# Single output staging tile with one store semaphore, and the step loop split between unrolled and rolled steps shifted by one

A Trainium2 kernel in raw Bass, reviewed for correctness before it was run.

## The reference

~~~python
import numpy as np
import jax
import jax.numpy as jnp
def _softmax(x, axis=-1):
    return jax.nn.softmax(x, axis=axis)
def _gelu(x):
    return jax.nn.gelu(x, approximate=True)
def _silu(x):
    return jax.nn.silu(x)
def _sigmoid(x):
    return jax.nn.sigmoid(x)
def _layernorm(x, axis=-1, eps=1e-05):
    m = jnp.mean(x, axis=axis, keepdims=True)
    v = jnp.var(x, axis=axis, keepdims=True)
    return (x - m) / jnp.sqrt(v + eps)
def _scatter_add(tgt, idx, src, axis=0):
    return tgt.at[idx].add(src)
def _segment_sum(src, seg, n):
    return jax.ops.segment_sum(src, seg, n)
kernel_name = 'mk_adaln_d1_jaxref_r8_9651f8'
def setup_inputs(seed: int=0):
    np.random.seed(seed)
    _w = jnp.asarray
    def _L0_attn_setup():
        import jax, jax.numpy as jnp
        import numpy as np
        D_MODEL = 128
        N_HEADS = 16
        HEAD_DIM = D_MODEL // N_HEADS
        EPS_ATTN = 1e-06
        EPS_LN = 1e-05
        def layer_norm(x, gamma, beta):
            mu = jnp.mean(x, axis=-1, keepdims=True)
            var = jnp.var(x, axis=-1, keepdims=True)
            return (x - mu) * jax.lax.rsqrt(var + EPS_LN) * gamma + beta
        def linear_attention(x, Wq, bq, Wk, bk, Wv, bv, Wo, bo):
            N, L, _ = x.shape
            H, Dh = (N_HEADS, HEAD_DIM)
            Q = (x @ Wq + bq).reshape(N, L, H, Dh)
            K = (x @ Wk + bk).reshape(N, L, H, Dh)
            V = (x @ Wv + bv).reshape(N, L, H, Dh)
            Q = jax.nn.elu(Q) + 1.0
            K = jax.nn.elu(K) + 1.0
            KV = jnp.einsum('nshd,nshm->nhmd', K, V)
            Ksum = K.sum(axis=1)
            Z = 1.0 / (jnp.einsum('nlhd,nhd->nlh', Q, Ksum) + EPS_ATTN)
            out = jnp.einsum('nlhd,nhmd,nlh->nlhm', Q, KV, Z)
            out = out.reshape(N, L, H * Dh)
            return out @ Wo + bo
        key = jax.random.key(seed)
        ks = jax.random.split(key, 16)
        s = 1.0 / np.sqrt(D_MODEL)
        inp = {'x': jax.random.normal(ks[0], (4, 512, D_MODEL), dtype=jnp.float32), 'Wq': jax.random.normal(ks[1], (D_MODEL, D_MODEL), dtype=jnp.float32) * s, 'bq': jnp.zeros((D_MODEL,), jnp.float32), 'Wk': jax.random.normal(ks[2], (D_MODEL, D_MODEL), dtype=jnp.float32) * s, 'bk': jnp.zeros((D_MODEL,), jnp.float32), 'Wv': jax.random.normal(ks[3], (D_MODEL, D_MODEL), dtype=jnp.float32) * s, 'bv': jnp.zeros((D_MODEL,), jnp.float32), 'Wo': jax.random.normal(ks[4], (D_MODEL, D_MODEL), dtype=jnp.float32) * s, 'bo': jnp.zeros((D_MODEL,), jnp.float32), 'W1': jax.random.normal(ks[5], (D_MODEL, 4 * D_MODEL), dtype=jnp.float32) * s, 'b1': jnp.zeros((4 * D_MODEL,), jnp.float32), 'W2': jax.random.normal(ks[6], (4 * D_MODEL, D_MODEL), dtype=jnp.float32) * (0.5 * s), 'b2': jnp.zeros((D_MODEL,), jnp.float32), 'g1': jnp.ones((D_MODEL,), jnp.float32), 'beta1': jnp.zeros((D_MODEL,), jnp.float32), 'g2': jnp.ones((D_MODEL,), jnp.float32), 'beta2': jnp.zeros((D_MODEL,), jnp.float32)}
        return inp
    _L0_attn_in = _L0_attn_setup()
    def _L0_ffn_setup():
        import jax, jax.numpy as jnp
        import numpy as np
        DIM = 128
        def _reference_tuple_inner(x, W_r, W_k, W_v, mu_r, mu_k):
            B, T, C = x.shape
            x_prev = jnp.concatenate([jnp.zeros((B, 1, C), x.dtype), x[:, :-1, :]], axis=1)
            xr = mu_r * x + (1.0 - mu_r) * x_prev
            xk = mu_k * x + (1.0 - mu_k) * x_prev
            r = jax.nn.sigmoid(jnp.einsum('btc,dc->btd', xr, W_r))
            k = jnp.einsum('btc,dc->btd', xk, W_k)
            k_act = jnp.square(jax.nn.relu(k))
            out = r * jnp.einsum('btc,dc->btd', k_act, W_v)
            new_state = x[:, -1, :]
            return (out, new_state)
        key = jax.random.key(seed)
        ks = jax.random.split(key, 6)
        B, T, C = (8, 256, DIM)
        x = jax.random.normal(ks[0], (B, T, C), dtype=jnp.float32)
        s = 1.0 / np.sqrt(C)
        W_r = jax.random.uniform(ks[1], (C, C), jnp.float32, -s, s)
        W_k = jax.random.uniform(ks[2], (C, C), jnp.float32, -s, s)
        W_v = jax.random.uniform(ks[3], (C, C), jnp.float32, -s, s)
        mu_r = jax.random.uniform(ks[4], (C,), jnp.float32)
        mu_k = jax.random.uniform(ks[5], (C,), jnp.float32)
        return {'x': x, 'W_r': W_r, 'W_k': W_k, 'W_v': W_v, 'mu_r': mu_r, 'mu_k': mu_k}
    _L0_ffn_in = _L0_ffn_setup()
    _L0_c = _w((lambda *s: np.random.randn(*s).astype(np.float32) * 0.05)(16, 128))
    _L0_wmod = _w((lambda *s: np.random.randn(*s).astype(np.float32) * 0.05)(128, 6 * 128) * 128 ** (-0.5))
    _d = {'L0_attn_x': _L0_attn_in['x'], 'L0_attn_Wq': _L0_attn_in['Wq'], 'L0_attn_bq': _L0_attn_in['bq'], 'L0_attn_Wk': _L0_attn_in['Wk'], 'L0_attn_bk': _L0_attn_in['bk'], 'L0_attn_Wv': _L0_attn_in['Wv'], 'L0_attn_bv': _L0_attn_in['bv'], 'L0_attn_Wo': _L0_attn_in['Wo'], 'L0_attn_bo': _L0_attn_in['bo'], 'L0_attn_W1': _L0_attn_in['W1'], 'L0_attn_b1': _L0_attn_in['b1'], 'L0_attn_W2': _L0_attn_in['W2'], 'L0_attn_b2': _L0_attn_in['b2'], 'L0_attn_g1': _L0_attn_in['g1'], 'L0_attn_beta1': _L0_attn_in['beta1'], 'L0_attn_g2': _L0_attn_in['g2'], 'L0_attn_beta2': _L0_attn_in['beta2'], 'L0_ffn_W_r': _L0_ffn_in['W_r'], 'L0_ffn_W_k': _L0_ffn_in['W_k'], 'L0_ffn_W_v': _L0_ffn_in['W_v'], 'L0_ffn_mu_r': _L0_ffn_in['mu_r'], 'L0_ffn_mu_k': _L0_ffn_in['mu_k'], 'L0_c': _L0_c, 'L0_wmod': _L0_wmod}
    _x0 = _d['L0_attn_x']
    _d['L0_attn_x'] = jax.random.normal(jax.random.fold_in(jax.random.key(seed), 1), (16, 256, 128), dtype=_x0.dtype)
    del _x0
    return _d
def reference(L0_attn_x, L0_attn_Wq, L0_attn_bq, L0_attn_Wk, L0_attn_bk, L0_attn_Wv, L0_attn_bv, L0_attn_Wo, L0_attn_bo, L0_attn_W1, L0_attn_b1, L0_attn_W2, L0_attn_b2, L0_attn_g1, L0_attn_beta1, L0_attn_g2, L0_attn_beta2, L0_ffn_W_r, L0_ffn_W_k, L0_ffn_W_v, L0_ffn_mu_r, L0_ffn_mu_k, L0_c, L0_wmod):
    def _L0_attn_ref(x, Wq, bq, Wk, bk, Wv, bv, Wo, bo, W1, b1, W2, b2, g1, beta1, g2, beta2):
        import jax, jax.numpy as jnp
        import numpy as np
        D_MODEL = 128
        N_HEADS = 16
        HEAD_DIM = D_MODEL // N_HEADS
        EPS_ATTN = 1e-06
        EPS_LN = 1e-05
        def layer_norm(x, gamma, beta):
            mu = jnp.mean(x, axis=-1, keepdims=True)
            var = jnp.var(x, axis=-1, keepdims=True)
            return (x - mu) * jax.lax.rsqrt(var + EPS_LN) * gamma + beta
        def linear_attention(x, Wq, bq, Wk, bk, Wv, bv, Wo, bo):
            N, L, _ = x.shape
            H, Dh = (N_HEADS, HEAD_DIM)
            Q = (x @ Wq + bq).reshape(N, L, H, Dh)
            K = (x @ Wk + bk).reshape(N, L, H, Dh)
            V = (x @ Wv + bv).reshape(N, L, H, Dh)
            Q = jax.nn.elu(Q) + 1.0
            K = jax.nn.elu(K) + 1.0
            KV = jnp.einsum('nshd,nshm->nhmd', K, V)
            Ksum = K.sum(axis=1)
            Z = 1.0 / (jnp.einsum('nlhd,nhd->nlh', Q, Ksum) + EPS_ATTN)
            out = jnp.einsum('nlhd,nhmd,nlh->nlhm', Q, KV, Z)
            out = out.reshape(N, L, H * Dh)
            return out @ Wo + bo
        x = x + linear_attention(x, Wq, bq, Wk, bk, Wv, bv, Wo, bo)
        x = layer_norm(x, g1, beta1)
        y = jax.nn.relu(x @ W1 + b1) @ W2 + b2
        return layer_norm(x + y, g2, beta2)
    def _L0_ffn_ref(x, W_r, W_k, W_v, mu_r, mu_k):
        import jax, jax.numpy as jnp
        import numpy as np
        DIM = 128
        def _reference_tuple_inner(x, W_r, W_k, W_v, mu_r, mu_k):
            B, T, C = x.shape
            x_prev = jnp.concatenate([jnp.zeros((B, 1, C), x.dtype), x[:, :-1, :]], axis=1)
            xr = mu_r * x + (1.0 - mu_r) * x_prev
            xk = mu_k * x + (1.0 - mu_k) * x_prev
            r = jax.nn.sigmoid(jnp.einsum('btc,dc->btd', xr, W_r))
            k = jnp.einsum('btc,dc->btd', xk, W_k)
            k_act = jnp.square(jax.nn.relu(k))
            out = r * jnp.einsum('btc,dc->btd', k_act, W_v)
            new_state = x[:, -1, :]
            return (out, new_state)
        return _reference_tuple_inner(x, W_r, W_k, W_v, mu_r, mu_k)[0]
    x = L0_attn_x
    mod = (_silu(L0_c) @ L0_wmod).reshape(L0_c.shape[0], 6, 1, -1)
    sa, ca, ga, sb, cb, gb = (mod[:, 0], mod[:, 1], mod[:, 2], mod[:, 3], mod[:, 4], mod[:, 5])
    ga = (2 * (ga >= 0) - 1) * jnp.maximum(jnp.abs(ga), 0.25)
    gb = (2 * (gb >= 0) - 1) * jnp.maximum(jnp.abs(gb), 0.25)
    h = _layernorm(x, axis=-1) * (1 + ca) + sa
    x = x + ga * _L0_attn_ref(h, L0_attn_Wq, L0_attn_bq, L0_attn_Wk, L0_attn_bk, L0_attn_Wv, L0_attn_bv, L0_attn_Wo, L0_attn_bo, L0_attn_W1, L0_attn_b1, L0_attn_W2, L0_attn_b2, L0_attn_g1, L0_attn_beta1, L0_attn_g2, L0_attn_beta2)
    h = _layernorm(x, axis=-1) * (1 + cb) + sb
    x = x + gb * _L0_ffn_ref(h, L0_ffn_W_r, L0_ffn_W_k, L0_ffn_W_v, L0_ffn_mu_r, L0_ffn_mu_k)
    return x
_drawn_inputs = setup_inputs
def setup_inputs(seed=0):
    import zlib
    import numpy as np
    out = dict(_drawn_inputs(seed))
    spreads = {'L0_attn_bq': (0.0, 0.8),
     'L0_attn_bk': (0.0, 0.8),
     'L0_attn_bv': (0.0, 0.352),
     'L0_attn_bo': (0.0, 0.343),
     'L0_attn_b1': (0.0, 0.601),
     'L0_attn_b2': (0.0, 0.404),
     'L0_attn_g1': (1.0, 0.2),
     'L0_attn_beta1': (0.0, 0.385),
     'L0_attn_g2': (1.0, 0.2),
     'L0_attn_beta2': (0.0, 0.312)}
    factors = {'L0_attn_Wq': 8.0,
     'L0_attn_Wk': 7.658,
     'L0_attn_Wv': 3.552,
     'L0_ffn_W_r': 8.0,
     'L0_ffn_W_k': 3.05,
     'L0_ffn_W_v': 2.807,
     'L0_ffn_mu_r': 8.0,
     'L0_ffn_mu_k': 4.788}
    for name, (base, spread) in spreads.items():
        noise = np.random.default_rng([zlib.crc32(name.encode()), seed]).standard_normal(out[name].shape)
        drawn = base * np.exp(spread * noise) if base else spread * noise
        out[name] = jnp.asarray(drawn.astype(out[name].dtype))
    for name, factor in factors.items():
        out[name] = (out[name] * factor).astype(out[name].dtype)
    return out
~~~

## The kernel before

This version passed the check below.

~~~python
from contextlib import ExitStack
import numpy as np
import concourse.bass as bass
from concourse import mybir
F32 = mybir.dt.float32
BF16 = mybir.dt.bfloat16
ALU = mybir.AluOpType
ACT = mybir.ActivationFunctionType
S, L, D = 16, 256, 128
NC = L // 128
H, DH = 16, 8
FF = 4
EPS_ATTN = 1e-6
EPS_LN = 1e-5
STEPS_DEEP = 4
CA, CB, SA, SB = range(4)
BV_ROW, G_ROW, GB_ROW, GATE_ROW = range(4)
ROWS = ("bq", "g1", "beta1", "b1", "mu_r", "mu_k")
def build(nc, a, out, scratch):
    with ExitStack() as ctx:
        def sb(name, shape, dt=F32):
            return ctx.enter_context(nc.sbuf_tensor(name, shape, dt))
        def sem(name):
            return ctx.enter_context(nc.semaphore(name))
        banks = [ctx.enter_context(nc.psum_tensor(f"bank{i}", [128, 512], F32)) for i in range(8)]
        wq, wk, wv, wo = (sb(n, [128, D]) for n in ("wq", "wk", "wv", "wo"))
        w1 = sb("w1", [128, FF * 128])
        w2 = sb("w2", [128, FF, D])
        wmod = sb("wmod", [128, 6 * D])
        mix_w = sb("mix_w", [128, 3, D])
        mix_wT = sb("mix_wT", [128, 3 * D])
        ident = sb("ident", [128, 128])
        ones = sb("ones", [128, 1])
        headmask = sb("headmask", [128, H, DH])
        power = sb("power", [128, NC])
        eps = sb("eps", [128, NC])
        ones3 = sb("ones3", [3, L], BF16)
        neg1 = sb("neg1", [128, 1])
        c_in = sb("c_in", [S, D])
        tanh_c = sb("tanh_c", [128, S])
        silu2 = sb("silu2", [128, S])
        siluT = sb("siluT", [128, S])
        modT = sb("modT", [128, 4 * S])
        vec_rows = sb("vec_rows", [8, 128])
        vec_cols = sb("vec_cols", [128, 8])
        row_in = sb("row_in", [S, 3, D])
        gate_sign = sb("gate_sign", [S, 2, D])
        gate_pos = sb("gate_pos", [S, 2, D])
        gate_size = sb("gate_size", [S, 2, D])
        gates = sb("gates", [S, 2, D])
        mod_rows = sb("mod_rows", [S, 4, D])
        bias3 = sb("bias3", [3, 4, D])
        part_hi = sb("part_hi", [3, 4, D], BF16)
        part_mid = sb("part_mid", [3, 4, D], BF16)
        part_lo = sb("part_lo", [3, 4, D], BF16)
        rest1 = sb("rest1", [3, 4, D])
        rest2 = sb("rest2", [3, 4, D])
        pick1 = sb("pick1", [3, 4, D])
        pick2 = sb("pick2", [3, 4, D])
        bias_parts = sb("bias_parts", [3, 4, D], BF16)
        x_all = sb("x_all", [128, S * NC, D])
        bv_row = [sb(f"bv_row{p}", [128, D]) for p in range(2)]
        gm_rows = [sb(f"gm_rows{p}", [128, 3, D]) for p in range(2)]
        n1 = [sb(f"n1_{p}", [128, NC, D]) for p in range(2)]
        hT = [sb(f"hT{p}", [128, L]) for p in range(2)]
        exp_k = sb("exp_k", [128, NC, D])
        k_sb = sb("k_sb", [128, NC, D])
        exp_q = sb("exp_q", [128, L])
        qT = sb("qT", [128, L])
        a_sb = sb("a_sb", [128, D + 1])
        wv_mod = sb("wv_mod", [128, D])
        ksum = a_sb[:, D:D + 1]
        kv_raw = sb("kv_raw", [128, D])
        kvs = sb("kvs", [128, D + H])
        den = sb("den", [128, NC, H])
        rden = sb("rden", [128, NC, H])
        att = sb("att", [128, NC, D])
        attT = sb("attT", [128, L])
        ny = sb("ny", [128, NC, D])
        x1T = sb("x1T", [128, L])
        hid = sb("hid", [128, FF, L])
        z1 = sb("z1", [128, NC, D])
        xb = sb("xb", [128, NC, D])
        x2 = [sb(f"x2_{p}", [128, NC, D]) for p in range(2)]
        n3 = sb("n3", [128, NC, D])
        h2T = sb("h2T", [128, 1 + L])
        diff = sb("diff", [128, L])
        xrT = sb("xrT", [128, L])
        xkT = sb("xkT", [128, L])
        tanh_r = sb("tanh_r", [128, NC, D])
        relu_k = sb("relu_k", [128, L])
        ksqT = sb("ksqT", [128, L])
        wv_gate = sb("wv_gate", [128, D])
        prod = sb("prod", [128, NC, D])
        out_sb = [sb(f"out_sb{p}", [128, NC, D]) for p in range(2)]
        NORMS = ("n1", "ny", "z", "n3")
        stats = {n: sb(f"stats_{n}", [128, NC, 6]) for n in NORMS}
        mv = {n: sb(f"mv_{n}", [128, NC, 2]) for n in NORMS}
        vare = {n: sb(f"vare_{n}", [128, NC]) for n in NORMS}
        rstd = {n: sb(f"rstd_{n}", [128, NC]) for n in NORMS}
        x_in = [sem(f"x_in{i}") for i in range(4)]
        c_loaded, wmod_loaded, vec_loaded, kq_loaded = map(sem, ("c_loaded", "wmod_loaded", "vec_loaded", "kq_loaded"))
        wvo_loaded, w1_loaded, w2_loaded, mix_loaded = map(sem, ("wvo_loaded", "w1_loaded", "w2_loaded", "mix_loaded"))
        row_loaded, bias_loaded, rows_stored = map(sem, ("row_loaded", "bias_loaded", "rows_stored"))
        bv_in = [sem(f"bv_in{p}") for p in range(2)]
        gm_in = [sem(f"gm_in{p}") for p in range(2)]
        stored = [sem(f"stored{p}") for p in range(2)]
        const_pool, const_dve = sem("const_pool"), sem("const_dve")
        pe_setup, act_setup, dve_setup = sem("pe_setup"), sem("act_setup"), sem("dve_setup")
        parts = sem("parts")
        (hT_mm, u_mm, x1T_mm, v_mm, k_mm, q_mm, attT_mm, w1a_mm, w1b_mm, h2T_mm, y_mm, aks_mm, z_mm, r_mm,
         kk_mm, kv_mm) = map(sem, ("hT_mm u_mm x1T_mm v_mm k_mm q_mm attT_mm w1a_mm w1b_mm h2T_mm y_mm aks_mm "
                                   "z_mm r_mm kk_mm kv_mm").split())
        (hT_ok, x1T_ok, expk_ok, expq_ok, attT_ok, hida_ok, hidb_ok, h2T_ok, a_ok, tanh_ok, reluk_ok) = map(
            sem, "hT_ok x1T_ok expk_ok expq_ok attT_ok hida_ok hidb_ok h2T_ok a_ok tanh_ok reluk_ok".split())
        (n1_ok, ny_ok, n3_ok, k_ok, q_ok, wvm_ok, kvr_ok, den_ok, rden_ok, att_ok, z1_ok, x2_ok, mix_ok,
         prod_ok) = map(sem, ("n1_ok ny_ok n3_ok k_ok q_ok wvm_ok kvr_ok den_ok rden_ok att_ok z1_ok x2_ok mix_ok "
                              "prod_ok").split())
        stats_ok = {n: sem(f"stats_ok_{n}") for n in NORMS}
        mv_ok = {n: sem(f"mv_ok_{n}") for n in NORMS}
        s16_ok, kv_ok, xb_ok, diff_ok, ksq_ok, wvg_ok, out_ok = map(
            sem, "s16_ok kv_ok xb_ok diff_ok ksq_ok wvg_ok out_ok".split())
        vare_ok = {n: sem(f"vare_ok_{n}") for n in NORMS}
        rstd_ok = {n: sem(f"rstd_ok_{n}") for n in NORMS}
        x_dram = a["x"].rearrange("s (c p) d -> p (s c) d", p=128)
        out_dram = out.rearrange("s (c p) d -> s p c d", p=128)
        def chunked(bank):
            return bank[:, 0:NC * D].rearrange("p (c d) -> p c d", c=NC)
        def steps(eng, step):
            for t in range(STEPS_DEEP):
                step(0, t)
            with eng.Fori(STEPS_DEEP // 2, S // 2 - 1) as j:
                for off in range(2):
                    step(j, off)
            for t in range(S - 2, S + STEPS_DEEP):
                step(0, t)
        def live(j, off):
            return not isinstance(j, int) or 0 <= off < S
        def need(eng, signal, count, most=S):
            if isinstance(count, int):
                count = min(count, most)
                if count <= 0:
                    return
            eng.wait_ge(signal, count)
        block = ctx.enter_context(nc.Block())
        @block.sync
        def _(sp):
            sp.dma_start(x_all[:, 0:NC, :], x_dram[:, 0:NC, :]).then_inc(x_in[0], 16)
            sp.dma_start(wmod[:, :], a["wmod"]).then_inc(wmod_loaded, 16)
            sp.dma_start(wk[:, :], a["Wk"]).then_inc(kq_loaded, 16)
            sp.dma_start(wq[:, :], a["Wq"]).then_inc(kq_loaded, 16)
            sp.dma_start(x_all[:, NC:2 * NC, :], x_dram[:, NC:2 * NC, :]).then_inc(x_in[1], 16)
            sp.dma_start(wv[:, :], a["Wv"]).then_inc(wvo_loaded, 16)
            sp.dma_start(wo[:, :], a["Wo"]).then_inc(wvo_loaded, 16)
            sp.dma_start(x_all[:, 2 * NC:4 * NC, :], x_dram[:, 2 * NC:4 * NC, :]).then_inc(x_in[2], 16)
            sp.dma_start(w1[:, :], a["W1"]).then_inc(w1_loaded, 16)
            sp.dma_start(w2[:, :, :], a["W2"].rearrange("(f p) d -> p f d", p=128)).then_inc(w2_loaded, 16)
            for i, name in enumerate(("W_r", "W_k", "W_v")):
                sp.dma_start(mix_w[:, i, :], a[name]).then_inc(mix_loaded, 16)
            sp.dma_start(x_all[:, 4 * NC:, :], x_dram[:, 4 * NC:, :]).then_inc(x_in[3], 16)
            sp.wait_ge(dve_setup, 8)
            sp.dma_start(scratch, mod_rows[:, :, :]).then_inc(rows_stored, 16)
            sp.wait_ge(rows_stored, 16)
            def load_bv(j, off):
                if not live(j, off):
                    return
                s, p = 2 * j + off, off % 2
                need(sp, kvr_ok, s - 1)
                sp.dma_start(bv_row[p][:, :], scratch[bass.ds(s, 1), BV_ROW, :].broadcast_to([128, D])).then_inc(bv_in[p], 16)
            def load_gm(j, off):
                if not live(j, off):
                    return
                s, p = 2 * j + off, off % 2
                need(sp, wvg_ok, s - 1)
                sp.dma_start(gm_rows[p][:, :, :],
                             scratch[bass.ds(s, 1), G_ROW:, :].broadcast_to([128, 3, D])).then_inc(gm_in[p], 16)
            def store(j, off):
                if not live(j, off):
                    return
                s, p = 2 * j + off, off % 2
                need(sp, out_ok, s + 1)
                sp.dma_start(out_dram[bass.ds(s, 1), :, :, :].squeeze(0), out_sb[p][:, :, :]).then_inc(stored[p], 16)
            load_bv(0, 0)
            def step(j, off):
                load_bv(j, off + 1)
                store(j, off - 4)
                load_gm(j, off - 1)
            steps(sp, step)
            for p in range(2):
                sp.wait_ge(stored[p], 16 * (S // 2))
        @block.scalar
        def _(act):
            act.dma_start(c_in[:, :], a["c"]).then_inc(c_loaded, 16)
            for i, name in enumerate(("g1", "beta1", "mu_r", "mu_k")):
                act.dma_start(vec_rows[i:i + 1, :], a[name].rearrange("(a d) -> a d", a=1)).then_inc(vec_loaded, 16)
            act.dma_start(vec_rows[4:8, :], a["b1"].rearrange("(a d) -> a d", d=128)).then_inc(vec_loaded, 16)
            for i, name in enumerate(("bk", "bq", "bo", "b2")):
                act.dma_start(bias3[:, i, :], a[name].rearrange("(a d) -> a d", a=1).broadcast_to([3, D])).then_inc(bias_loaded, 16)
            for i, name in enumerate(("g2", "beta2", "bv")):
                act.dma_start(row_in[:, i, :], a[name].rearrange("(a d) -> a d", a=1).broadcast_to([S, D])).then_inc(row_loaded, 16)
            act.wait_ge(pe_setup, 1)
            nc.scalar.activation(tanh_c[:, :], banks[0][:, 0:S], ACT.Tanh, scale=0.5).then_inc(act_setup, 1)
            act.wait_ge(pe_setup, 2)
            nc.scalar.activation(vec_cols[:, :], banks[5][:, 0:8], ACT.Copy).then_inc(act_setup, 1)
            act.wait_ge(pe_setup, 6)
            nc.scalar.activation(mix_wT[:, :], banks[7][:, 0:3 * D], ACT.Copy).then_inc(act_setup, 1)
            act.wait_ge(act_setup, 2)
            def col(i):
                return vec_cols[:, i:i + 1]
            g1_col, beta1_col = col(0), col(1)
            act.wait_ge(dve_setup, 3)
            def step(j, off):
                t = 2 * j + off
                sa, sb_, sd, sc = t, t - 1, t - 2, t - 3
                if live(j, off):
                    need(act, y_mm, sa - 1)
                    need(act, hT_mm, sa + 1)
                    nc.scalar.activation(hT[off % 2][:, :], banks[0][:, 0:L], ACT.Identity,
                                         scale=modT[:, bass.ds(CA * S + t, 1)],
                                         bias=modT[:, bass.ds(SA * S + t, 1)]).then_inc(hT_ok, 1)
                if live(j, off - 2):
                    need(act, x1T_mm, sd + 1)
                    nc.scalar.activation(x1T[:, :], banks[2][:, 0:L], ACT.Identity, scale=g1_col,
                                         bias=beta1_col).then_inc(x1T_ok, 1)
                if live(j, off):
                    need(act, k_mm, sa + 1)
                    nc.scalar.activation(exp_k[:, :, :], chunked(banks[4]), ACT.Exp, bias=neg1[:, :]).then_inc(expk_ok, 1)
                    need(act, q_mm, sa + 1)
                    nc.scalar.activation(exp_q[:, :], banks[5][:, 0:L], ACT.Exp, bias=neg1[:, :]).then_inc(expq_ok, 1)
                if live(j, off - 1):
                    need(act, attT_mm, sb_ + 1)
                    nc.scalar.activation(attT[:, :], banks[0][:, 0:L], ACT.Copy).then_inc(attT_ok, 1)
                if live(j, off - 2):
                    need(act, w1a_mm, sd + 1)
                    for f in range(FF):
                        if f == 2:
                            need(act, w1b_mm, sd + 1)
                        last = nc.scalar.activation(hid[:, f, :], banks[7 if f < 2 else 6][:, (f % 2) * L:(f % 2 + 1) * L],
                                                    ACT.Relu, bias=col(4 + f))
                        if f % 2:
                            last.then_inc(hidb_ok if f == 3 else hida_ok, 1)
                if live(j, off - 3):
                    need(act, h2T_mm, sc + 1)
                    nc.scalar.activation(h2T[:, 1:1 + L], banks[2][:, 0:L], ACT.Identity,
                                         scale=modT[:, bass.ds(CB * S + sc, 1)],
                                         bias=modT[:, bass.ds(SB * S + sc, 1)]).then_inc(h2T_ok, 1)
                if live(j, off):
                    need(act, aks_mm, sa + 1)
                    nc.scalar.activation(a_sb[:, :], banks[3][:, 0:D + 1], ACT.Copy).then_inc(a_ok, 1)
                if live(j, off - 3):
                    need(act, r_mm, sc + 1)
                    nc.scalar.activation(tanh_r[:, :, :], chunked(banks[5]), ACT.Tanh, scale=0.5).then_inc(tanh_ok, 1)
                    need(act, kk_mm, sc + 1)
                    nc.scalar.activation(relu_k[:, :], banks[7][:, 0:L], ACT.Relu).then_inc(reluk_ok, 1)
            steps(act, step)
        @block.gpsimd
        def _(pool):
            nc.gpsimd.memset(ident[:, :], 0.0).then_inc(const_pool, 1)
            nc.gpsimd.memset(headmask[:, :, :], 1.0).then_inc(const_pool, 1)
            pool.wait_ge(const_pool, 2)
            nc.gpsimd.affine_select(out=ident[:, :], in_=ident[:, :], compare_op=ALU.not_equal, fill=1.0, base=0,
                                    pattern=[[-1, 128]], channel_multiplier=1).then_inc(const_pool, 1)
            nc.gpsimd.affine_select(out=headmask[:, :, :], in_=headmask[:, :, :], compare_op=ALU.is_ge, fill=0.0,
                                    base=0, pattern=[[-DH, H], [0, DH]], channel_multiplier=1).then_inc(const_pool, 1)
            pool.wait_ge(const_pool, 4)
            nc.gpsimd.affine_select(out=headmask[:, :, :], in_=headmask[:, :, :], compare_op=ALU.is_ge, fill=0.0,
                                    base=DH - 1, pattern=[[DH, H], [0, DH]], channel_multiplier=-1).then_inc(const_pool, 1)
            pool.wait_ge(const_pool, 5)
            pool.wait_ge(const_dve, 6)
            def norm_scale(name, count):
                need(pool, mv_ok[name], count)
                nc.gpsimd.tensor_tensor(vare[name][:, :], mv[name][:, :, 1], eps[:, :], ALU.add).then_inc(vare_ok[name], 1)
                need(pool, vare_ok[name], count)
                nc.gpsimd.tensor_tensor(rstd[name][:, :], vare[name][:, :], power[:, :], ALU.pow).then_inc(rstd_ok[name], 1)
            norm_scale("n1", 1)
            def step(j, off):
                t = 2 * j + off
                sa, sb_, sd, sc, se = t, t - 1, t - 2, t - 3, t - 4
                if live(j, off - 4):
                    need(pool, stored[off % 2], 16 * (j + (off - 4) // 2), 16 * S)
                    need(pool, prod_ok, se + 1)
                    nc.gpsimd.tensor_tensor(out_sb[off % 2][:, :, :], x2[off % 2][:, :, :], prod[:, :, :],
                                            ALU.add).then_inc(out_ok, 1)
                if live(j, off - 3):
                    norm_scale("n3", sc + 1)
                if live(j, off + 1):
                    norm_scale("n1", sa + 2)
                if live(j, off - 3):
                    need(pool, h2T_ok, sc + 1)
                    nc.gpsimd.tensor_tensor(diff[:, :], h2T[:, 1:1 + L], h2T[:, 0:L], ALU.subtract).then_inc(diff_ok, 1)
                if live(j, off - 1):
                    norm_scale("ny", sb_ + 1)
                if live(j, off):
                    need(pool, a_ok, sa + 1)
                    nc.gpsimd.tensor_tensor(kvs[:, D:D + H], headmask[:, :, 0], ksum[:, 0:1].broadcast_to([128, H]),
                                            ALU.mult).then_inc(s16_ok, 1)
                if live(j, off - 2):
                    need(pool, x2_ok, sd)
                    need(pool, gm_in[off % 2], 16 * (j + (off - 2) // 2 + 1), 16 * S)
                    nc.gpsimd.tensor_tensor(xb[:, :, :], x_all[:, bass.ds(NC * sd, NC), :],
                                            gm_rows[off % 2][:, GB_ROW - 1:GB_ROW, :].broadcast_to([128, NC, D]),
                                            ALU.add).then_inc(xb_ok, 1)
                if live(j, off):
                    need(pool, kvr_ok, sa + 1)
                    nc.gpsimd.tensor_tensor(kvs[:, 0:D], kv_raw[:, :], headmask[:, :, :].rearrange("p h d -> p (h d)"),
                                            ALU.mult).then_inc(kv_ok, 1)
                if live(j, off - 2):
                    norm_scale("z", sd + 1)
                if live(j, off - 3):
                    need(pool, reluk_ok, sc + 1)
                    nc.gpsimd.tensor_tensor(ksqT[:, :], relu_k[:, :], relu_k[:, :], ALU.mult).then_inc(ksq_ok, 1)
                    nc.gpsimd.tensor_tensor(wv_gate[:, :], mix_wT[:, 2 * D:3 * D], gm_rows[(off - 3) % 2][:, GATE_ROW - 1, :],
                                            ALU.mult).then_inc(wvg_ok, 1)
            pool.wait_ge(act_setup, 3)
            steps(pool, step)
        @block.vector
        def _(dve):
            nc.vector.memset(ones[:, :], 1.0).then_inc(const_dve, 1)
            nc.vector.memset(neg1[:, :], -1.0).then_inc(const_dve, 1)
            nc.vector.memset(ones3[:, :], 1.0).then_inc(const_dve, 1)
            nc.vector.memset(h2T[:, 0:1], 0.0).then_inc(const_dve, 1)
            nc.vector.memset(eps[:, :], EPS_LN).then_inc(const_dve, 1)
            nc.vector.memset(power[:, :], -0.5).then_inc(const_dve, 1)
            def norm_stats(name, source):
                for c in range(NC):
                    last = nc.vector.bn_stats(stats[name][:, c, :], source(c))
                last.then_inc(stats_ok[name], 1)
            def norm_mv(name):
                for c in range(NC):
                    last = nc.vector.bn_aggr(mv[name][:, c, :], stats[name][:, c, :])
                last.then_inc(mv_ok[name], 1)
            def normalise(name, dest, source, count, signal):
                need(dve, rstd_ok[name], count)
                for c in range(NC):
                    last = nc.vector.tensor_scalar(dest[:, c, :], source(c), mv[name][:, c, 0:1], rstd[name][:, c:c + 1],
                                                   ALU.subtract, ALU.mult)
                last.then_inc(signal, 1)
            def x_chunk(j, off):
                return lambda c: x_all[:, bass.ds(NC * (2 * j + off) + c, 1), :].squeeze(1)
            dve.wait_ge(x_in[0], 16)
            norm_stats("n1", x_chunk(0, 0))
            dve.wait_ge(stats_ok["n1"], 1)
            norm_mv("n1")
            dve.wait_ge(act_setup, 1)
            nc.vector.scalar_tensor_tensor(silu2[:, :], tanh_c[:, :], 1.0, banks[0][:, 0:S], ALU.add, ALU.mult).then_inc(dve_setup, 1)
            normalise("n1", n1[0], x_chunk(0, 0), 1, n1_ok)
            dve.wait_ge(dve_setup, 1)
            nc.vector.tensor_scalar(siluT[:, :], silu2[:, :], 0.5, None, ALU.mult).then_inc(dve_setup, 1)
            dve.wait_ge(bias_loaded, 64)
            dve.wait_ge(const_pool, 5)
            nc.vector.tensor_scalar(bias3[:, 0:2, :], bias3[:, 0:2, :], 1.0, None, ALU.add).then_inc(parts, 1)
            dve.wait_ge(parts, 1)
            nc.vector.tensor_copy(part_hi[:, :, :], bias3[:, :, :]).then_inc(parts, 1)
            dve.wait_ge(parts, 2)
            nc.vector.tensor_tensor(rest1[:, :, :], bias3[:, :, :], part_hi[:, :, :], ALU.subtract).then_inc(parts, 1)
            dve.wait_ge(parts, 3)
            nc.vector.tensor_copy(part_mid[:, :, :], rest1[:, :, :]).then_inc(parts, 1)
            dve.wait_ge(parts, 4)
            nc.vector.tensor_tensor(rest2[:, :, :], rest1[:, :, :], part_mid[:, :, :], ALU.subtract).then_inc(parts, 1)
            dve.wait_ge(parts, 5)
            nc.vector.tensor_copy(part_lo[:, :, :], rest2[:, :, :]).then_inc(parts, 1)
            nc.vector.tensor_scalar(pick1[:, :, :], part_hi[:, :, :], ident[0:3, 0:1], None, ALU.mult).then_inc(parts, 1)
            dve.wait_ge(parts, 7)
            nc.vector.scalar_tensor_tensor(pick2[:, :, :], part_mid[:, :, :], ident[0:3, 1:2], pick1[:, :, :], ALU.mult,
                                           ALU.add).then_inc(parts, 1)
            dve.wait_ge(parts, 8)
            nc.vector.scalar_tensor_tensor(bias_parts[:, :, :], part_lo[:, :, :], ident[0:3, 2:3], pick2[:, :, :], ALU.mult,
                                           ALU.add).then_inc(parts, 1)
            dve.wait_ge(pe_setup, 3)
            nc.vector.tensor_scalar(modT[:, 0:2 * S], banks[1][:, 0:2 * S], 1.0, None, ALU.add)
            nc.vector.tensor_copy(modT[:, 2 * S:4 * S], banks[1][:, 2 * S:4 * S]).then_inc(dve_setup, 1)
            def gate_rows():
                dve.wait_ge(pe_setup, 4)
                dve.wait_ge(row_loaded, 48)
                raw = banks[2][0:S, 0:2 * D].rearrange("p (k d) -> p k d", k=2)
                nc.vector.tensor_scalar(gate_sign[:, :, :], raw, 0.0, 2.0, ALU.is_ge, ALU.mult)
                nc.vector.tensor_scalar(gate_pos[:, :, :], raw, 0.25, None, ALU.max).then_inc(dve_setup, 1)
                dve.wait_ge(dve_setup, 4)
                nc.vector.scalar_tensor_tensor(gate_size[:, :, :], raw, -1.0, gate_pos[:, :, :], ALU.mult,
                                               ALU.max).then_inc(dve_setup, 1)
                dve.wait_ge(dve_setup, 5)
                nc.vector.scalar_tensor_tensor(gates[:, :, :], gate_sign[:, :, :], -1.0, gate_size[:, :, :], ALU.add,
                                               ALU.mult).then_inc(dve_setup, 1)
                dve.wait_ge(dve_setup, 6)
                nc.vector.tensor_tensor(mod_rows[:, G_ROW, :], gates[:, 0, :], row_in[:, 0, :], ALU.mult)
                nc.vector.tensor_tensor(mod_rows[:, GB_ROW, :], gates[:, 0, :], row_in[:, 1, :], ALU.mult)
                nc.vector.tensor_scalar(mod_rows[:, GATE_ROW, :], gates[:, 1, :], 0.5, None, ALU.mult).then_inc(dve_setup, 1)
                dve.wait_ge(pe_setup, 5)
                nc.vector.tensor_tensor(mod_rows[:, BV_ROW, :], banks[3][0:S, 0:D], row_in[:, 2, :], ALU.add).then_inc(dve_setup, 1)
            gate_rows()
            def step(j, off):
                t = 2 * j + off
                sa, sb_, sd, sc, se = t, t - 1, t - 2, t - 3, t - 4
                u = banks[1][:, 0:NC * (D + H)].rearrange("p (c e) -> p c e", c=NC)
                y = chunked(banks[1])
                z = chunked(banks[6])
                if live(j, off - 3):
                    need(dve, rstd_ok["z"], sc + 1)
                    for c in range(NC):
                        last = nc.vector.scalar_tensor_tensor(z1[:, c, :], z[:, c, :], mv["z"][:, c, 0:1],
                                                              gm_rows[(off - 3) % 2][:, G_ROW - 1, :], ALU.subtract, ALU.mult)
                    last.then_inc(z1_ok, 1)
                if live(j, off - 1):
                    need(dve, u_mm, sb_ + 1)
                    nc.vector.tensor_scalar(den[:, :, :], u[:, :, D:D + H], EPS_ATTN, None, ALU.add).then_inc(den_ok, 1)
                if live(j, off - 3):
                    need(dve, z1_ok, sc + 1)
                    need(dve, xb_ok, sc + 1)
                    need(dve, out_ok, sc - 1)
                    for c in range(NC):
                        last = nc.vector.scalar_tensor_tensor(x2[(off - 3) % 2][:, c, :], z1[:, c, :], rstd["z"][:, c:c + 1],
                                                              xb[:, c, :], ALU.mult, ALU.add)
                    last.then_inc(x2_ok, 1)
                if live(j, off - 1):
                    need(dve, den_ok, sb_ + 1)
                    nc.vector.reciprocal(rden[:, :, :], den[:, :, :]).then_inc(rden_ok, 1)
                    need(dve, rden_ok, sb_ + 1)
                    for c in range(NC):
                        last = nc.vector.tensor_tensor(att[:, c, :].rearrange("p (h d) -> p h d", h=H),
                                                       u[:, c, 0:D].rearrange("p (h d) -> p h d", h=H),
                                                       rden[:, c, :].unsqueeze(2).broadcast_to([128, H, DH]), ALU.mult)
                    last.then_inc(att_ok, 1)
                if live(j, off - 3):
                    need(dve, x2_ok, sc + 1)
                    norm_stats("n3", lambda c: x2[(off - 3) % 2][:, c, :])
                    need(dve, stats_ok["n3"], sc + 1)
                if live(j, off - 4):
                    need(dve, v_mm, se + 1)
                    need(dve, out_ok, se)
                    nc.vector.scalar_tensor_tensor(prod[:, :, :], tanh_r[:, :, :], 1.0, chunked(banks[3]), ALU.add,
                                                   ALU.mult).then_inc(prod_ok, 1)
                if live(j, off - 3):
                    norm_mv("n3")
                if live(j, off + 1):
                    if isinstance(j, int) and off < 4:
                        dve.wait_ge(x_in[(1, 2, 2, 3)[off]], 16)
                    norm_stats("n1", x_chunk(j, off + 1))
                    need(dve, stats_ok["n1"], sa + 2)
                if live(j, off):
                    need(dve, expk_ok, sa + 1)
                    nc.vector.scalar_tensor_tensor(k_sb[:, :, :], exp_k[:, :, :], 1.0, chunked(banks[4]), ALU.min,
                                                   ALU.max).then_inc(k_ok, 1)
                if live(j, off + 1):
                    norm_mv("n1")
                if live(j, off - 3):
                    need(dve, h2T_mm, sc)
                    normalise("n3", n3, lambda c: x2[(off - 3) % 2][:, c, :], sc + 1, n3_ok)
                if live(j, off):
                    need(dve, expq_ok, sa + 1)
                    nc.vector.scalar_tensor_tensor(qT[:, :], exp_q[:, :], 1.0, banks[5][:, 0:L], ALU.min,
                                                   ALU.max).then_inc(q_ok, 1)
                    need(dve, kv_mm, sa)
                    nc.vector.tensor_scalar(wv_mod[:, :], wv[:, :], modT[:, bass.ds(CA * S + t, 1)], None,
                                            ALU.mult).then_inc(wvm_ok, 1)
                if live(j, off - 1):
                    need(dve, y_mm, sb_ + 1)
                    norm_stats("ny", lambda c: y[:, c, :])
                    need(dve, stats_ok["ny"], sb_ + 1)
                if live(j, off + 1):
                    need(dve, aks_mm, sa)
                    normalise("n1", n1[(off + 1) % 2], x_chunk(j, off + 1), sa + 2, n1_ok)
                if live(j, off - 1):
                    norm_mv("ny")
                if live(j, off - 1):
                    normalise("ny", ny, lambda c: y[:, c, :], sb_ + 1, ny_ok)
                if live(j, off - 3):
                    need(dve, diff_ok, sc + 1)
                    nc.vector.scalar_tensor_tensor(xrT[:, :], diff[:, :], vec_cols[:, 2:3], h2T[:, 0:L], ALU.mult, ALU.add)
                    nc.vector.scalar_tensor_tensor(xkT[:, :], diff[:, :], vec_cols[:, 3:4], h2T[:, 0:L], ALU.mult,
                                                   ALU.add).then_inc(mix_ok, 1)
                if live(j, off - 2):
                    need(dve, z_mm, sd + 1)
                    norm_stats("z", lambda c: z[:, c, :])
                    need(dve, stats_ok["z"], sd + 1)
                if live(j, off):
                    need(dve, kv_mm, sa + 1)
                    need(dve, a_ok, sa + 1)
                    need(dve, bv_in[off % 2], 16 * (j + off // 2 + 1), 16 * S)
                    nc.vector.scalar_tensor_tensor(kv_raw[:, :], bv_row[off % 2][:, :], ksum[:, 0:1], banks[3][:, 0:D],
                                                   ALU.mult, ALU.add).then_inc(kvr_ok, 1)
                if live(j, off - 2):
                    norm_mv("z")
            dve.wait_ge(act_setup, 2)
            dve.wait_ge(wvo_loaded, 32)
            steps(dve, step)
        @block.tensor
        def _(pe):
            pe.wait_ge(const_pool, 5)
            pe.wait_ge(c_loaded, 16)
            nc.tensor.transpose(banks[0][:, 0:S], c_in[:, :], ident[0:S, 0:S]).then_inc(pe_setup, 1)
            pe.wait_ge(vec_loaded, 80)
            nc.tensor.transpose(banks[5][:, 0:8], vec_rows[:, :], ident[0:8, 0:8]).then_inc(pe_setup, 1)
            pe.wait_ge(dve_setup, 2)
            pe.wait_ge(wmod_loaded, 16)
            for i, chunk in enumerate((1, 4, 0, 3)):
                last = nc.tensor.matmul(banks[1][:, i * S:(i + 1) * S], wmod[:, chunk * D:(chunk + 1) * D], siluT[:, :],
                                        start=True, stop=True)
            last.then_inc(pe_setup, 1)
            for i, chunk in enumerate((2, 5)):
                last = nc.tensor.matmul(banks[2][0:S, i * D:(i + 1) * D], siluT[:, :], wmod[:, chunk * D:(chunk + 1) * D],
                                        start=True, stop=True)
            last.then_inc(pe_setup, 1)
            pe.wait_ge(dve_setup, 3)
            pe.wait_ge(wvo_loaded, 32)
            nc.tensor.matmul(banks[3][0:S, 0:D], modT[:, SA * S:(SA + 1) * S], wv[:, :], start=True, stop=True).then_inc(pe_setup, 1)
            pe.wait_ge(mix_loaded, 48)
            for i in range(3):
                last = nc.tensor.transpose(banks[7][:, i * D:(i + 1) * D], mix_w[:, i, :], ident[:, :])
            last.then_inc(pe_setup, 1)
            pe.wait_ge(kq_loaded, 32)
            pe.wait_ge(w1_loaded, 16)
            pe.wait_ge(w2_loaded, 16)
            pe.wait_ge(parts, 9)
            pe.wait_ge(act_setup, 3)
            wrT, wkT = mix_wT[:, 0:D], mix_wT[:, D:2 * D]
            def transpose_in(bank, tile, signal):
                for c in range(NC):
                    last = nc.tensor.transpose(bank[:, c * 128:(c + 1) * 128], tile[:, c, :], ident[:, :])
                last.then_inc(signal, 1)
            def bias_into(bank, i):
                nc.tensor.matmul(chunked(bank), ones3[:, 0:128], bias_parts[:, i:i + 1, :].broadcast_to([3, NC, D]),
                                 start=True, stop=False)
            def residual_into(bank, tileT, c):
                return nc.tensor.matmul(bank[:, c * D:(c + 1) * D], tileT[:, c * 128:(c + 1) * 128], ident[:, :],
                                        start=False, stop=False, is_transpose=RES_TRANSPOSE)
            def feed_forward_out(f0, f1):
                for f in range(f0, f1):
                    for c in range(NC):
                        last = nc.tensor.matmul(banks[6][:, c * D:(c + 1) * D], hid[:, f, c * 128:(c + 1) * 128], w2[:, f, :],
                                                start=False, stop=(f == FF - 1 and c == NC - 1))
                return last
            def step(j, off):
                t = 2 * j + off
                sa, sb_, sd, sc, se = t, t - 1, t - 2, t - 3, t - 4
                if live(j, off):
                    need(pe, n1_ok, sa + 1)
                    need(pe, attT_ok, sa - 1)
                    transpose_in(banks[0], n1[off % 2], hT_mm)
                if live(j, off - 1):
                    need(pe, q_ok, sb_ + 1)
                    need(pe, s16_ok, sb_ + 1)
                    need(pe, kv_ok, sb_ + 1)
                    need(pe, ny_ok, sb_)
                    for c in range(NC):
                        last = nc.tensor.matmul(banks[1][:, c * (D + H):(c + 1) * (D + H)], qT[:, c * 128:(c + 1) * 128],
                                                kvs[:, :], start=True, stop=True)
                    last.then_inc(u_mm, 1)
                if live(j, off - 2):
                    need(pe, ny_ok, sd + 1)
                    need(pe, h2T_ok, sd - 1)
                    transpose_in(banks[2], ny, x1T_mm)
                if live(j, off - 4):
                    need(pe, ksq_ok, se + 1)
                    need(pe, wvg_ok, se + 1)
                    need(pe, kvr_ok, se + 4)
                    for c in range(NC):
                        last = nc.tensor.matmul(banks[3][:, c * D:(c + 1) * D], ksqT[:, c * 128:(c + 1) * 128], wv_gate[:, :],
                                                start=True, stop=True)
                    last.then_inc(v_mm, 1)
                if live(j, off):
                    need(pe, hT_ok, sa + 1)
                    need(pe, k_ok, sa)
                    bias_into(banks[4], 0)
                    for c in range(NC):
                        last = nc.tensor.matmul(banks[4][:, c * D:(c + 1) * D], hT[off % 2][:, c * 128:(c + 1) * 128],
                                                wk[:, :], start=False, stop=(c == NC - 1))
                    last.then_inc(k_mm, 1)
                    need(pe, q_ok, sa)
                    need(pe, tanh_ok, sa - 3)
                    nc.tensor.matmul(banks[5][:, 0:L], bias_parts[:, 1, :], ones3[:, :], start=True, stop=False)
                    nc.tensor.matmul(banks[5][:, 0:L], wq[:, :], hT[off % 2][:, :], start=False, stop=True).then_inc(q_mm, 1)
                if live(j, off - 1):
                    need(pe, att_ok, sb_ + 1)
                    need(pe, hT_ok, sb_ + 2)
                    transpose_in(banks[0], att, attT_mm)
                if live(j, off - 2):
                    need(pe, x1T_ok, sd + 1)
                    need(pe, hida_ok, sd)
                    need(pe, reluk_ok, sd - 1)
                    for f in range(2):
                        last = nc.tensor.matmul(banks[7][:, f * L:(f + 1) * L], w1[:, f * 128:(f + 1) * 128], x1T[:, :],
                                                start=True, stop=True)
                    last.then_inc(w1a_mm, 1)
                    need(pe, z1_ok, sd)
                    for f in range(2):
                        last = nc.tensor.matmul(banks[6][:, f * L:(f + 1) * L], w1[:, (2 + f) * 128:(3 + f) * 128],
                                                x1T[:, :], start=True, stop=True)
                    last.then_inc(w1b_mm, 1)
                if live(j, off - 3):
                    need(pe, n3_ok, sc + 1)
                    need(pe, x1T_ok, sc + 2)
                    transpose_in(banks[2], n3, h2T_mm)
                if live(j, off - 1):
                    need(pe, attT_ok, sb_ + 1)
                    bias_into(banks[1], 2)
                    for c in range(NC):
                        residual_into(banks[1], hT[(off - 1) % 2], c)
                        last = nc.tensor.matmul(banks[1][:, c * D:(c + 1) * D], attT[:, c * 128:(c + 1) * 128], wo[:, :],
                                                start=False, stop=(c == NC - 1))
                    last.then_inc(y_mm, 1)
                if live(j, off):
                    need(pe, k_ok, sa + 1)
                    if live(j, off - 4):
                        need(pe, prod_ok, se + 1)
                    else:
                        need(pe, kvr_ok, sa)
                    for c in range(NC):
                        nc.tensor.matmul(banks[3][:, 0:D], n1[off % 2][:, c, :], k_sb[:, c, :], start=(c == 0),
                                         stop=(c == NC - 1))
                    for c in range(NC):
                        last = nc.tensor.matmul(banks[3][:, D:D + 1], k_sb[:, c, :], ones[:, :], start=(c == 0),
                                                stop=(c == NC - 1))
                    last.then_inc(aks_mm, 1)
                if live(j, off - 2):
                    need(pe, hidb_ok, sd + 1)
                    bias_into(banks[6], 3)
                    for c in range(NC):
                        residual_into(banks[6], x1T, c)
                    feed_forward_out(0, 2)
                if live(j, off):
                    need(pe, a_ok, sa + 1)
                    need(pe, wvm_ok, sa + 1)
                    nc.tensor.matmul(banks[3][:, 0:D], a_sb[:, 0:D], wv_mod[:, :], start=True, stop=True).then_inc(kv_mm, 1)
                if live(j, off - 2):
                    feed_forward_out(2, FF).then_inc(z_mm, 1)
                if live(j, off - 3):
                    need(pe, mix_ok, sc + 1)
                    need(pe, q_ok, sc + 4)
                    for c in range(NC):
                        last = nc.tensor.matmul(banks[5][:, c * D:(c + 1) * D], xrT[:, c * 128:(c + 1) * 128], wrT,
                                                start=True, stop=True)
                    last.then_inc(r_mm, 1)
                    need(pe, hida_ok, sc + 2)
                    nc.tensor.matmul(banks[7][:, 0:L], wkT, xkT[:, :], start=True, stop=True).then_inc(kk_mm, 1)
            steps(pe, step)
RES_TRANSPOSE = True
_NAMES = ("x", "Wq", "bq", "Wk", "bk", "Wv", "bv", "Wo", "bo", "W1", "b1", "W2", "b2", "g1", "beta1", "g2", "beta2")
_INS = {f"L0_attn_{n}": n for n in _NAMES}
_INS |= {f"L0_ffn_{n}": n for n in ("W_r", "W_k", "W_v", "mu_r", "mu_k")}
_INS |= {"L0_c": "c", "L0_wmod": "wmod"}
def kernel(**inputs):
    import concourse.bacc as bacc
    from concourse.bass_utils import run_bass_kernel_spmd
    nc = bacc.Bacc("TRN2", target_bir_lowering=False, num_devices=1)
    arrays, aps = {}, {}
    for name, short in _INS.items():
        arr = np.ascontiguousarray(inputs[name])
        arrays[f"in_{name}"] = arr
        aps[short] = nc.dram_tensor(f"in_{name}", arr.shape, mybir.dt.from_np(arr.dtype), kind="ExternalInput").ap()
    out = nc.dram_tensor("out", (S, L, D), F32, kind="ExternalOutput").ap()
    scratch = nc.dram_tensor("mod_rows_dram", (S, 4, D), F32, kind="Internal").ap()
    build(nc, aps, out, scratch)
    r = run_bass_kernel_spmd(nc, [arrays], core_ids=[0])
    return r.results[0]["out"]
~~~

## The change

The change stages each finished sample in one `out_sb` tile instead of two and tracks every output store with a single semaphore, `stored`. The Pool engine waits until all earlier stores have landed before it overwrites the tile. The pipeline schedule now unrolls steps 0 to 4, runs the hardware loop with offsets 1 and 2, and unrolls the tail from step 15. This saves an SBUF tile and a semaphore while the arithmetic stays the same.

~~~diff
--- before.py
+++ after.py
@@ -91,9 +91,9 @@
         relu_k = sb("relu_k", [128, L])
         ksqT = sb("ksqT", [128, L])
         wv_gate = sb("wv_gate", [128, D])
         prod = sb("prod", [128, NC, D])
-        out_sb = [sb(f"out_sb{p}", [128, NC, D]) for p in range(2)]
+        out_sb = sb("out_sb", [128, NC, D])
         NORMS = ("n1", "ny", "z", "n3")
         stats = {n: sb(f"stats_{n}", [128, NC, 6]) for n in NORMS}
         mv = {n: sb(f"mv_{n}", [128, NC, 2]) for n in NORMS}
         vare = {n: sb(f"vare_{n}", [128, NC]) for n in NORMS}
@@ -103,9 +103,9 @@
         wvo_loaded, w1_loaded, w2_loaded, mix_loaded = map(sem, ("wvo_loaded", "w1_loaded", "w2_loaded", "mix_loaded"))
         row_loaded, bias_loaded, rows_stored = map(sem, ("row_loaded", "bias_loaded", "rows_stored"))
         bv_in = [sem(f"bv_in{p}") for p in range(2)]
         gm_in = [sem(f"gm_in{p}") for p in range(2)]
-        stored = [sem(f"stored{p}") for p in range(2)]
+        stored = sem("stored")
         const_pool, const_dve = sem("const_pool"), sem("const_dve")
         pe_setup, act_setup, dve_setup = sem("pe_setup"), sem("act_setup"), sem("dve_setup")
         parts = sem("parts")
         (hT_mm, u_mm, x1T_mm, v_mm, k_mm, q_mm, attT_mm, w1a_mm, w1b_mm, h2T_mm, y_mm, aks_mm, z_mm, r_mm,
@@ -126,14 +126,14 @@
         out_dram = out.rearrange("s (c p) d -> s p c d", p=128)
         def chunked(bank):
             return bank[:, 0:NC * D].rearrange("p (c d) -> p c d", c=NC)
         def steps(eng, step):
-            for t in range(STEPS_DEEP):
+            for t in range(STEPS_DEEP + 1):
                 step(0, t)
             with eng.Fori(STEPS_DEEP // 2, S // 2 - 1) as j:
-                for off in range(2):
+                for off in (1, 2):
                     step(j, off)
-            for t in range(S - 2, S + STEPS_DEEP):
+            for t in range(S - 1, S + STEPS_DEEP):
                 step(0, t)
         def live(j, off):
             return not isinstance(j, int) or 0 <= off < S
         def need(eng, signal, count, most=S):
@@ -176,19 +176,18 @@
                              scratch[bass.ds(s, 1), G_ROW:, :].broadcast_to([128, 3, D])).then_inc(gm_in[p], 16)
             def store(j, off):
                 if not live(j, off):
                     return
-                s, p = 2 * j + off, off % 2
+                s = 2 * j + off
                 need(sp, out_ok, s + 1)
-                sp.dma_start(out_dram[bass.ds(s, 1), :, :, :].squeeze(0), out_sb[p][:, :, :]).then_inc(stored[p], 16)
+                sp.dma_start(out_dram[bass.ds(s, 1), :, :, :].squeeze(0), out_sb[:, :, :]).then_inc(stored, 16)
             load_bv(0, 0)
             def step(j, off):
                 load_bv(j, off + 1)
                 store(j, off - 4)
                 load_gm(j, off - 1)
             steps(sp, step)
-            for p in range(2):
-                sp.wait_ge(stored[p], 16 * (S // 2))
+            sp.wait_ge(stored, 16 * S)
         @block.scalar
         def _(act):
             act.dma_start(c_in[:, :], a["c"]).then_inc(c_loaded, 16)
             for i, name in enumerate(("g1", "beta1", "mu_r", "mu_k")):
@@ -276,11 +275,11 @@
             def step(j, off):
                 t = 2 * j + off
                 sa, sb_, sd, sc, se = t, t - 1, t - 2, t - 3, t - 4
                 if live(j, off - 4):
-                    need(pool, stored[off % 2], 16 * (j + (off - 4) // 2), 16 * S)
+                    need(pool, stored, 16 * se, 16 * S)
                     need(pool, prod_ok, se + 1)
-                    nc.gpsimd.tensor_tensor(out_sb[off % 2][:, :, :], x2[off % 2][:, :, :], prod[:, :, :],
+                    nc.gpsimd.tensor_tensor(out_sb[:, :, :], x2[off % 2][:, :, :], prod[:, :, :],
                                             ALU.add).then_inc(out_ok, 1)
                 if live(j, off - 3):
                     norm_scale("n3", sc + 1)
                 if live(j, off + 1):
~~~

## The check

The check is the build for the chip, then a run in the instruction-level simulator with its race detector on. The run must end, and the outputs must be finite and agree with the reference within bounds. The ways it can end:

A. it passes
B. a data race: two accesses to the same memory (SBUF, PSUM or DRAM) that nothing orders, a PSUM bank conflict among them
C. a semaphore race: a wait that different increments can meet, or an increment or clear that is not ordered with a wait and can change what the wait sees
D. deadlock or hang: instructions wait on each other for ever, whether the build finds the cycle, the simulator stops, or the run times out
E. NaN or inf turns up in an output or on the way
F. wrong values: finite, but they differ from the reference by more than the check allows
G. a read of memory that was never written or still holds another tile's data, or an access out of bounds
H. the build refuses the kernel: no space, an operand or instruction that the hardware rules do not allow, or a check of the builder such as low-precision accumulation
I. the chip stops the program with an error

## The review, before the run

**Step coverage.** The prologue runs t = 0..4. `eng.Fori(STEPS_DEEP // 2, S // 2 - 1)` gives j = 2..6, and offsets 1 and 2 give t = 5,6 up to 13,14. The tail runs 15..19. Every step from 0 to 19 runs once on each of the five engines.

**Parity under the new offsets.** Buffer choice goes by `off % 2`, and t = 2j + off has the same parity. `x2[(off - 3) % 2]` gives 0 for off = 1 and 1 for off = 2, matching t - 3. `hT[(off - 1) % 2]`, `n1[(off + 1) % 2]` and the `gm_rows` choices also agree.

**Counts that contain off // 2.**
- `bv_in`: `16 * (j + off // 2 + 1)` is 16(j+1) at off 1, for odd samples up to 2j+1. At off 2 it is 16(j+2), for even samples up to 2j+2. Both are exact.
- `gm_in`: `(off - 2) // 2` is -1 at off 1, giving 16j for odd samples up to 2j-1. At off 2 it gives 16(j+1). Both are exact.
- At t = 4, now a plain integer step, the counts are 48 for `bv_in[0]` (samples 0, 2, 4) and 32 for `gm_in[0]` (samples 0, 2). Both are right.

**Clipping and bounds in the rolled part.** `need` clips only integers, and the loop now reaches t = 14. The largest counts there are `sa + 2` = 16, `sb_ + 2` = 15, `sc + 4` = 15 and `se + 4` = 14. None exceeds S = 16. `live` is always true in the loop, and the furthest look-ahead is sample 15, so `x_chunk` ends at chunk 31 of 32. The `x_in` waits use integer off 0..3, all in the prologue. The off 3 wait on `x_in[3]` covers samples 4 to 15.

**`out_sb`, the place that deserves the least trust.** Pool writes it and the SP store reads it. Sample se is written after `need(pool, stored, 16 * se, 16 * S)`, so stores 0..se-1 have all landed. The store waits on `need(sp, out_ok, s + 1)`. Both directions are ordered. At se = 0 the helper returns without a wait, and the tile has no reader yet. In the loop the value runs from 16 (j = 2, off 1) to 160; the last one is 240.

**`stored` as one semaphore.** The Trainium skill's DMA page warns that two DMAs in flight on one semaphore can meet a threshold early. That cannot happen here. Store s needs `out_ok` s+1, which Pool raises only after `stored` reached 16s, so at most one store is in flight. There are 16 stores (one in the prologue, ten in the loop, five in the tail), so `sp.wait_ge(stored, 16 * S)` meets exactly 256.

**Deadlock from the tighter coupling.** Pool step t waits for the store in SP step t-1. That store waits for Pool step t-1 and stands behind `load_bv`, which needs `kvr_ok` t-1 from DVE step t-2. The preceding `load_gm` in SP step t-2 needs `wvg_ok` t-4 from Pool step t-2. DVE at step t needs `out_ok` t-4 for both `x2` and `prod`, which Pool step t-1 raises. Every edge points to an earlier step, so there is no cycle.

**Other buffers.** `x2` reuse still waits on `out_ok` sc-1, and `prod` on `out_ok` se. The PSUM waits are untouched. For example, bank 3 goes through `kvr_ok` se+4, `prod_ok`, `a_ok` and `kvr_ok`, and bank 5 through `q_ok` and `tanh_ok`. The change only adds ordering between Pool and SP.

**Build and numerics.** The shapes of `out_sb` and the DRAM slice agree, and no `out_sb[p]` or `stored[p]` remains. `16 * se` is an affine expression of the kind already used in `NC * sd`. SBUF use falls, and no arithmetic changes. What remains open is an unknown tool limit on a semaphore value of 256, or a flaw in the loop expressions that cannot be seen here.

Chances: A 93%, B 2%, C 1%, D 2%, E 0.3%, F 0.7%, G 0.3%, H 0.5%, I 0.2%.

Forecast: A

## The result

The version passed the check.

## Which parts matter

Each of these was run through the same check:

- the change without its part at lines 180 to 182 (from `s, p = 2 * j + off, off % 2`) of the kernel before: was refused by the build ("IndexError: too many indices for AP: access pattern is 2-dimensional, but 3 were indexed /   line 188, in _: steps(sp, step) /   line 131, in steps: step(0, t)")

## Why

**The staging tile.** Pool writes `out_sb` and the SP store reads it. Before writing sample se, Pool runs `need(pool, stored, 16 * se, 16 * S)`. Each store adds 16, so this holds Pool until stores 0 to se-1 have all landed. The store of sample s runs `need(sp, out_ok, s + 1)`, so it reads only after Pool's add for that sample. Both directions are ordered by a semaphore, which one tile requires.

The old expression, `16 * (j + (off - 4) // 2)`, counted stores of one parity. Kept on the single semaphore, it would ask for 0 at j = 2, off = 1, where Pool writes sample 1. Store 0 might then still be reading the tile. That would be a data race (not run).

**One semaphore for all stores.** The Trainium skill's page "DMA: Bandwidth & Descriptors" says a threshold can pass early when two DMAs in flight share a semaphore. Here store s cannot be issued until Pool has written sample s. Pool does that only once `stored` has reached 16s. At most one store is in flight, so no other store can fill the count early. Two tiles under one shared semaphore, with a wait one store looser, would lose this (not run).

**The final count.** The first live store is at t = 4 in the prologue. The loop issues ten (t = 5 to 14) and the tail five (t = 15 to 19). That is 16 stores and 256 increments, exactly `sp.wait_ge(stored, 16 * S)`.

**The shifted split.** The prologue covers t = 0 to 4, the loop covers j = 2 to 6 with offsets 1 and 2, and the tail starts at `S - 1`. The three edits must move together. With the loop left at `range(2)`, step 4 would run twice and step 14 never. With the tail left at `S - 2`, step 14 would run twice (neither run).

Parity picks by `off % 2` survive, because 2j is even. The floor divisions survive too. `gm_in` asks for 16j at off 1 and 16(j+1) at off 2, which matches the loads of that parity.

**The end of the loop.** `need` clips integers only. At t = 14 the largest loop wait on a semaphore that rises by one per sample is `sa + 2` = 16, exactly S, and `x_chunk` reads sample 15. One more rolled step would address sample 16, past the end of `x_all`. The 17th increments it waits for would come from that same step, since `live` is always true in the loop (not run).

**Deadlock.** Pool's wait at step t is met by the store that SP issues in its step t-1. That store needs Pool's `out_ok` from step t-1. SP's earlier `load_bv` and `load_gm` need only DVE and Pool work up to step t-2. The tighter coupling therefore closes no cycle.

**The partial version.** With the three lines in `store` left as they were, the build refused the kernel: "IndexError: too many indices for AP: access pattern is 2-dimensional, but 3 were indexed". `out_sb[p]` of the new tile is already two-dimensional, so `[:, :, :]` does not fit. The tile and its store must change together, and the builder enforces that.

**Not settled.** No run left out the new Pool wait or the shifted split. That the wait is necessary, and what the slips above would do, rests on reading. The old split also began with a wait of 0 and passed, so nothing shown proves that the shift was needed.

## On a chip

The pass leaves open what the stricter hand-over costs in time: each Pool write to `out_sb` now waits for the previous store to complete, and the skill's DMA page puts a roughly fixed 2 µs on every DMA. It also leaves open, unchanged by this edit, the fp32 transposes with `start=False` in `residual_into`. The skill's page "PSUM — Partial Sum Buffer" says 1- and 2-byte transposes never accumulate but does not state that an fp32 one adds, and no chip run is shown.

## The review in hindsight

The forecast of A was right. The deciding step was the pair of counts around `out_sb`: Pool waits for 16·se, the store waits for `out_ok` s+1, "so at most one store is in flight". That closed the data race and the early-threshold semaphore race together. The count of 1 + 10 + 5 stores closed the final wait, and the check at t = 14 closed the unclipped counts.

There is one small flaw. "Every edge points to an earlier step" holds for the edges listed there when counted from Pool step t, although SP's store and `load_gm` wait on Pool work of their own step number. It does not hold for all of Pool's waits. Directly after the `stored` wait, Pool runs `need(pool, prod_ok, se + 1)`, which DVE raises in the same step t. This is harmless. The Pool results that DVE needs before that increment, such as `rstd_ok["z"]`, `xb_ok` and `out_ok`, come from Pool step t-1. PE's `v_mm` needs `ksq_ok` and `wvg_ok` from the same earlier step. The review should have named that edge before ruling out a cycle.

## What to carry to other kernels

When two staging buffers and their semaphores become one, rewrite the reuse count from per-parity to total, and check that a second DMA in flight on the shared semaphore cannot meet a threshold early. When the split between unrolled and rolled steps moves, list every step once, recompute each floor-divided count at the new offsets, and compare the largest unclipped wait with the increments that exist and the furthest index with the size of the tensor. An edit left half done may be caught at build time by the changed rank of a tensor, as here; that says nothing about a wrong count.
